# A change to a kernel

A Trainium2 kernel in Tile for eight cores. Each change is traced through the code before it is run; then its result is given, and at the end why.

## The inputs

From the reference program:

~~~python
kernel_name = 'mk_adaln_d1_jaxref_r8_658952'
_drawn_inputs = setup_float32
def setup_float32(seed: int=0):
    np.random.seed(seed)
    _w = jnp.asarray
    def _L0_attn_setup():
        import jax, jax.numpy as jnp
        import numpy as np
        D = 128
        key = jax.random.key(0)
        k0, k1, k2, k3 = jax.random.split(key, 4)
        x = jax.random.normal(k0, (4, 256, D), dtype=jnp.float32)
        Wk = jax.random.normal(k1, (D, D), dtype=jnp.float32) * 0.02
        Wq = jax.random.normal(k2, (D, D), dtype=jnp.float32) * 0.02
        Wv = jax.random.normal(k3, (D, D), dtype=jnp.float32) * 0.02
        return {'x': x, 'Wk': Wk, 'Wq': Wq, 'Wv': Wv}
    _L0_attn_in = _L0_attn_setup()
    def _L0_ffn_setup():
        import jax, jax.numpy as jnp
        import numpy as np
        B, S, H, E, K = (2, 128, 128, 8, 2)
        F = 4 * H
        key = jax.random.key(0)
        ks = jax.random.split(key, 8)
        std = 0.02
        return {'x': jax.random.normal(ks[0], (B, S, H), jnp.float32), 'gate_w': jax.random.normal(ks[1], (E, H), jnp.float32) * (std / np.sqrt(H)), 'gate_bias': jnp.zeros((E,), jnp.float32), 'Wu': jax.random.normal(ks[2], (E, F, H), jnp.float32) * std, 'bu': jnp.zeros((E, F), jnp.float32), 'Wd': jax.random.normal(ks[3], (E, H, F), jnp.float32) * std, 'bd': jnp.zeros((E, H), jnp.float32), 'sWu': jax.random.normal(ks[4], (F, H), jnp.float32) * std, 'sbu': jnp.zeros((F,), jnp.float32), 'sWd': jax.random.normal(ks[5], (H, F), jnp.float32) * std, 'sbd': jnp.zeros((H,), jnp.float32)}
    _L0_ffn_in = _L0_ffn_setup()
    _L0_c = _w((lambda *s: np.random.randn(*s).astype(np.float32) * 0.05)(2, 128))
    _L0_wmod = _w((lambda *s: np.random.randn(*s).astype(np.float32) * 0.05)(128, 6 * 128) * 128 ** (-0.5))
    _d = {'L0_attn_x': _L0_attn_in['x'], 'L0_attn_Wk': _L0_attn_in['Wk'], 'L0_attn_Wq': _L0_attn_in['Wq'], 'L0_attn_Wv': _L0_attn_in['Wv'], 'L0_ffn_gate_w': _L0_ffn_in['gate_w'], 'L0_ffn_gate_bias': _L0_ffn_in['gate_bias'], 'L0_ffn_Wu': _L0_ffn_in['Wu'], 'L0_ffn_bu': _L0_ffn_in['bu'], 'L0_ffn_Wd': _L0_ffn_in['Wd'], 'L0_ffn_bd': _L0_ffn_in['bd'], 'L0_ffn_sWu': _L0_ffn_in['sWu'], 'L0_ffn_sbu': _L0_ffn_in['sbu'], 'L0_ffn_sWd': _L0_ffn_in['sWd'], 'L0_ffn_sbd': _L0_ffn_in['sbd'], 'L0_c': _L0_c, 'L0_wmod': _L0_wmod}
    _x0 = _d['L0_attn_x']
    _d['L0_attn_x'] = jax.random.normal(jax.random.fold_in(jax.random.key(0), 1), (2, 2048, 128), dtype=_x0.dtype)
    del _x0
    return _d
def setup_float32(seed=0):
    import zlib
    import numpy as np
    out = dict(_drawn_inputs(seed))
    spreads = {'L0_ffn_gate_bias': (0.0, 0.352),
     'L0_ffn_bu': (0.0, 0.8),
     'L0_ffn_bd': (0.0, 0.467),
     'L0_ffn_sbu': (0.0, 0.8),
     'L0_ffn_sbd': (0.0, 2.0)}
    factors = {'L0_attn_Wk': 8.0,
     'L0_attn_Wq': 8.0,
     'L0_attn_Wv': 8.0,
     'L0_ffn_gate_w': 5.202,
     'L0_ffn_Wu': 6.016,
     'L0_ffn_Wd': 5.437,
     'L0_ffn_sWu': 8.0,
     'L0_ffn_sWd': 8.0,
     'L0_c': 2.695,
     'L0_wmod': 2.765}
    for name, (base, spread) in spreads.items():
        noise = np.random.default_rng([zlib.crc32(name.encode()), seed]).standard_normal(out[name].shape)
        drawn = base * np.exp(spread * noise) if base else spread * noise
        out[name] = jnp.asarray(drawn.astype(out[name].dtype))
    for name, factor in factors.items():
        out[name] = (out[name] * factor).astype(out[name].dtype)
    return out
def setup_inputs():
    return {k: jnp.asarray(v).astype(jnp.bfloat16) for k, v in setup_float32(0).items()}
~~~

## The kernel

This version passes the check below.

~~~python
import numpy as np
import ml_dtypes
import concourse.bass as bass
from concourse import mybir
from contextlib import ExitStack
BF = mybir.dt.bfloat16
F32 = mybir.dt.float32
I32 = mybir.dt.int32
ALU = mybir.AluOpType
ACTF = mybir.ActivationFunctionType
AX = mybir.AxisListType
NEG = -1e30
def input_shard_spec():
    eight = ("core_a", "core_b", "hbm")
    return {
        "L0_attn_x": ("core_a", None, None),
        "L0_c": ("core_a", None),
        "L0_ffn_Wu": (eight, None, None),
        "L0_ffn_Wd": (eight, None, None),
    }
def _mask_table():
    def tok(i):
        return 256 * (i // 2) + 2 * np.arange(128) + (i % 2)
    t = np.zeros((4, 2, 128, 4, 128), np.float32)
    for j in range(4):
        q = tok(j)
        for i in range(4):
            bad = tok(i)[:, None] > q[None, :]
            t[j, 0, :, i, :] = np.where(bad, NEG, 0.0)
            t[j, 1, :, i, :] = np.where(bad.T, NEG, 0.0)
    return t.reshape(4, 2, 128, 512).astype(ml_dtypes.bfloat16)
def kernel(tc, ins, outs):
    nc = tc.nc
    x = ins["L0_attn_x"][0]
    out = outs[0]
    G8 = [list(range(8))]
    masks = nc.inline_tensor(_mask_table(), name="mask_table")
    with ExitStack() as es:
        cp = es.enter_context(tc.tile_pool(name="cp", bufs=1))
        wp = es.enter_context(tc.tile_pool(name="wp", bufs=3))
        psA = es.enter_context(tc.psum_pool(name="psA", bufs=3))
        psB = es.enter_context(tc.psum_pool(name="psB", bufs=3))
        psO = es.enter_context(tc.psum_pool(name="psO", bufs=2))
        ET = mybir.EngineType
        ALL = {ET.PE, ET.Activation, ET.DVE, ET.Pool, ET.SP}
        manual = ExitStack()
        manual.enter_context(tc.manual_schedule(engines=ALL))
        ident = cp.tile([128, 128], BF, name="ident")
        nc.gpsimd.memset(ident[:], 0.0)
        nc.gpsimd.affine_select(
            out=ident[:], in_=ident[:], compare_op=ALU.not_equal, fill=1.0, base=0,
            pattern=[[-1, 128]], channel_multiplier=1,
        )
        epsT = cp.tile([128, 1], F32, name="epsT")
        nc.gpsimd.memset(epsT[:], 1e-5)
        identP = cp.tile([128, 128], BF, name="identP")
        nc.gpsimd.tensor_scalar(identP[:], ident[:], -1.0 / 128.0, None, ALU.add)
        cT = cp.tile([128, 1], BF, name="cT")
        xg = [cp.tile([128, 4, 128], BF, name=f"xg{g}") for g in range(4)]
        wmod = cp.tile([128, 768], BF, name="wmod")
        wqkv = cp.tile([128, 3, 128], BF, name="wqkv")
        def load_x(eng, g):
            eng.dma_start(
                out=xg[g][:].rearrange("p (b u) d -> p b u d", u=2),
                in_=x[512 * g : 512 * (g + 1), :].rearrange("(b p u) d -> p b u d", p=128, u=2),
            )
        nc.scalar.preload_act_table_set("natural_log_exp_and_others")
        nc.scalar.dma_start(out=cT[:], in_=ins["L0_c"].rearrange("o d -> d o"))
        nc.scalar.dma_start(out=wmod[:], in_=ins["L0_wmod"][:, :])
        nc.scalar.dma_start(out=wqkv[:, 0], in_=ins["L0_attn_Wq"][:, :])
        pid = nc.sync.partition_id()
        jp = pid % 4
        xqb = cp.tile([128, 4, 128], BF, name="xqb")
        nc.sync.dma_start(
            out=xqb[:],
            in_=x[:, :].rearrange("(s b p u) d -> b u p s d", s=4, b=2, u=2)[bass.ds(jp // 2, 1), bass.ds(jp % 2, 1)].rearrange(
                "b u p s d -> (b u p) s d"
            ),
        )
        load_x(nc.sync, 0)
        load_x(nc.sync, 1)
        nc.sync.dma_start(out=wqkv[:, 1], in_=ins["L0_attn_Wk"][:, :])
        mk = cp.tile([128, 512], BF, name="mk")
        nc.sync.dma_start(out=mk[:], in_=masks[bass.ds(jp, 1), 0, :, :].rearrange("o p f -> (o p) f"))
        load_x(nc.sync, 2)
        wun = cp.tile([128, 4, 128], BF, name="wun")
        nc.sync.dma_start(out=wun[:], in_=ins["L0_ffn_Wu"][0].rearrange("(n p) d -> p n d", p=128))
        wdn = cp.tile([128, 512], BF, name="wdn")
        nc.sync.dma_start(out=wdn[:], in_=ins["L0_ffn_Wd"][0])
        load_x(nc.sync, 3)
        swun = cp.tile([128, 4, 128], BF, name="swun")
        nc.sync.dma_start(out=swun[:], in_=ins["L0_ffn_sWu"][:, :].rearrange("(n p) d -> p n d", p=128))
        swdn = cp.tile([128, 512], BF, name="swdn")
        nc.sync.dma_start(out=swdn[:], in_=ins["L0_ffn_sWd"][:, :])
        mkq = cp.tile([128, 512], BF, name="mkq")
        nc.sync.dma_start(out=mkq[:], in_=masks[bass.ds(jp, 1), 1, :, :].rearrange("o p f -> (o p) f"))
        nc.gpsimd.dma_start(out=wqkv[:, 2], in_=ins["L0_attn_Wv"][:, :])
        misc = cp.tile([44, 128], BF, name="misc")
        nc.gpsimd.dma_start(out=misc[0:32, :], in_=ins["L0_ffn_bu"][:, :].rearrange("e (n p) -> (e n) p", p=128))
        nc.gpsimd.dma_start(out=misc[32:36, :], in_=ins["L0_ffn_sbu"][:].rearrange("(n p) -> n p", p=128))
        nc.gpsimd.dma_start(out=misc[36:44, :], in_=ins["L0_ffn_gate_w"][:, :])
        bd9 = cp.tile([9, 128], BF, name="bd9")
        nc.gpsimd.dma_start(out=bd9[0:8, :], in_=ins["L0_ffn_bd"][:, :])
        nc.gpsimd.dma_start(out=bd9[8:9, :], in_=ins["L0_ffn_sbd"][:].unsqueeze(0))
        gbias = cp.tile([128, 8], BF, name="gbias")
        nc.gpsimd.dma_start(out=gbias[:], in_=ins["L0_ffn_gate_bias"][:].unsqueeze(0).to_broadcast([128, 8]))
        ident32 = cp.tile([128, 128], F32, name="ident32")
        nc.gpsimd.tensor_copy(ident32[:], ident[:])
        wt = cp.tile([128, 4, 9], F32, name="wt")
        nc.gpsimd.memset(wt[:, :, 8:9], 0.1)
        def stats(src, pairs, name):
            t = cp.tile([128, pairs, 6], F32, name=f"st_{name}")
            for b in range(pairs):
                nc.vector.bn_stats(t[:, b], src(b).rearrange("p u d -> p d u"))
            return t
        def rstd(t, pairs, name):
            r = cp.tile([128, pairs, 2], F32, name=f"rs_{name}")
            nc.scalar.activation(r[:], t[:, :, 2::3], ACTF.Ln, scale=1.0 / 128.0, bias=epsT[:])
            nc.scalar.activation(r[:], r[:], ACTF.Exp, scale=-0.5)
            return r
        def normalise(eng, dst, src, st, rs, i):
            b, u = divmod(i, 2)
            eng.tensor_scalar(dst, src, st[:, b, 1 + 3 * u : 2 + 3 * u], rs[:, b, u : u + 1], ALU.subtract, ALU.mult)
        wz = cp.tile([128, 512], BF, name="wz")
        nc.vector.memset(wz[:], 0.0)
        pwarm = psA.tile([128, 512], F32, name="pwarm", tag="a")
        def warm(n, w=128):
            for _ in range(n):
                nc.tensor.matmul(pwarm[:, 0:w], lhsT=wz[:, 0:128], rhs=wz[:, 0:w], start=True, stop=True)
        xT = [cp.tile([128, 512], BF, name=f"xT{g}") for g in range(4)]
        V = [cp.tile([128, 4, 129], BF, name=f"V{g}") for g in range(4)]
        for g in range(4):
            nc.vector.memset(V[g][:, :, 128:129], 1.0)
        st = [None] * 4
        rs = [None] * 4
        def kstats(g):
            st[g] = stats(lambda b: xg[g][:, 2 * b : 2 * b + 2, :], 2, f"k{g}")
        def tr4(src):
            pz = psB.tile([128, 512], BF, name="pz", tag="b")
            for i in range(4):
                nc.tensor.transpose(pz[:, i * 128 : (i + 1) * 128], src[:, i], ident[:])
            return pz
        def trw(up, dn):
            pt = psB.tile([128, 1024], BF, name="pt", tag="b")
            for n in range(4):
                nc.tensor.transpose(pt[:, n * 128 : (n + 1) * 128], up[:, n, :], ident[:])
            for n in range(4):
                nc.tensor.transpose(pt[:, 512 + n * 128 : 512 + (n + 1) * 128], dn[:, n * 128 : (n + 1) * 128], ident[:])
            return pt
        ee = cp.tile([128, 3], F32, name="ee")
        warm(7, 512)
        nc.scalar.activation(ee[:, 0:1], cT[:], ACTF.Exp, scale=-1.0)
        nc.vector.tensor_scalar(ee[:, 1:2], ee[:, 0:1], 1.0, None, ALU.add)
        nc.vector.reciprocal(ee[:, 2:3], ee[:, 1:2])
        sc = cp.tile([128, 1], BF, name="sc")
        nc.vector.tensor_tensor(sc[:], ee[:, 2:3], cT[:], ALU.mult)
        sc2 = cp.tile([128, 128], BF, name="sc2")
        nc.vector.tensor_scalar(sc2[:], sc[:].to_broadcast([128, 128]), 2.0, None, ALU.mult)
        pc = psB.tile([128, 8], F32, name="pc", tag="b")
        for n, idx in enumerate((1, 0, 3, 4)):
            nc.tensor.matmul(pc[:, n : n + 1], lhsT=wmod[:, idx * 128 : (idx + 1) * 128], rhs=sc[:], start=True, stop=True)
        mods = cp.tile([128, 4], F32, name="mods")
        nc.vector.tensor_scalar(mods[:, 0:4:3], pc[:, 0:4:3], 1.0, None, ALU.add)
        nc.vector.tensor_copy(mods[:, 1:3], pc[:, 1:3])
        pg = psB.tile([128, 256], F32, name="pg", tag="b")
        nc.tensor.matmul(pg[:, 0:128], lhsT=sc2[:], rhs=wmod[:, 256:384], start=True, stop=True)
        nc.tensor.matmul(pg[:, 128:256], lhsT=sc2[:], rhs=wmod[:, 640:768], start=True, stop=True)
        warm(5)
        TP = cp.tile([128, 128], BF, name="TP")
        nc.vector.tensor_scalar(TP[:], identP[:], mods[:, 0:1], None, ALU.mult)
        sab = cp.tile([128, 128], BF, name="sab")
        nc.gpsimd.tensor_copy(sab[:], mods[:, 1:2].to_broadcast([128, 128]))
        stq = stats(lambda b: xqb[:, 2 * b : 2 * b + 2, :], 2, "q")
        rsq = rstd(stq, 2, "q")
        pw = psB.tile([128, 512], F32, name="pw", tag="b")
        nc.tensor.matmul(pw[:, 0:128], lhsT=wqkv[:, 0], rhs=TP[:], start=True, stop=True)
        nc.tensor.matmul(pw[:, 128:256], lhsT=wqkv[:, 1], rhs=TP[:], start=True, stop=True)
        nc.tensor.matmul(pw[:, 256:257], lhsT=wqkv[:, 0], rhs=sab[:, 0:1], start=True, stop=True)
        AA = cp.tile([128, 257], BF, name="AA")
        nc.scalar.copy(AA[:], pw[:, 0:257])
        gab = cp.tile([128, 256], F32, name="gab")
        gsg = cp.tile([128, 256], F32, name="gsg")
        ga2 = cp.tile([128, 256], F32, name="ga2")
        pgs = cp.tile([128, 256], F32, name="pgs")
        nc.vector.tensor_copy(pgs[:], pg[:])
        nc.vector.scalar_tensor_tensor(ga2[:, 0:128], pgs[:, 0:128], -1.0, pgs[:, 0:128], ALU.mult, ALU.max)
        nc.vector.tensor_scalar(gsg[:, 0:128], pgs[:, 0:128], 0.0, 0.5, ALU.is_ge, ALU.subtract)
        nc.vector.scalar_tensor_tensor(gab[:, 0:128], ga2[:, 0:128], 0.5, gsg[:, 0:128], ALU.max, ALU.mult)
        pM = psB.tile([128, 132], F32, name="pM", tag="b")
        nc.tensor.matmul(pM[:, 0:128], lhsT=AA[:, 0:128], rhs=AA[:, 128:256], start=True, stop=True)
        nc.tensor.matmul(pM[:, 128:129], lhsT=AA[:, 128:256], rhs=AA[:, 256:257], start=True, stop=True)
        M = cp.tile([128, 128], BF, name="M")
        m0 = cp.tile([128, 1], F32, name="m0")
        warm(3)
        pzx0 = tr4(xg[0])
        warm(6)
        zq = cp.tile([128, 4, 128], BF, name="zq")
        for i in range(4):
            r = rsq[:, i // 2, i % 2 : i % 2 + 1]
            if i == 3:
                nc.scalar.mul(zq[:, i], xqb[:, i], r)
            else:
                nc.vector.tensor_scalar(zq[:, i], xqb[:, i], r, None, ALU.mult)
        nc.scalar.mul(M[:], pM[:, 0:128], 1.0 / np.sqrt(128.0))
        nc.scalar.mul(m0[:], pM[:, 128:129], 1.0 / np.sqrt(128.0))
        pwv = psB.tile([128, 256], F32, name="pwv", tag="b")
        nc.tensor.matmul(pwv[:, 0:128], lhsT=TP[:], rhs=wqkv[:, 2], start=True, stop=True)
        nc.tensor.matmul(pwv[:, 128:256], lhsT=sab[:], rhs=wqkv[:, 2], start=True, stop=True)
        pzq = tr4(zq)
        kstats(0)
        zqT = cp.tile([128, 512], BF, name="zqT")
        nc.vector.tensor_copy(zqT[:], pzq[:])
        nc.scalar.copy(xT[0][:], pzx0[:])
        rs[0] = rstd(st[0], 2, "k0")
        WV = cp.tile([128, 128], BF, name="WV")
        nc.vector.tensor_tensor(WV[:], pwv[:, 0:128], gab[:, 0:128], ALU.mult)
        cst = cp.tile([128, 128], F32, name="cst")
        nc.vector.tensor_tensor(cst[:], pwv[:, 128:256], gab[:, 0:128], ALU.mult)
        warm(8)
        pG = psB.tile([128, 512], F32, name="pG", tag="b")
        nc.tensor.matmul(pG[:], lhsT=M[:], rhs=zqT[:], start=True, stop=True)
        G = cp.tile([128, 512], BF, name="G")
        nc.scalar.activation(G[:], pG[:], ACTF.Identity, bias=m0[:])
        xqc = cp.tile([128, 4, 128], F32, name="xqc")
        for s in range(4):
            nc.gpsimd.tensor_tensor(xqc[:, s], xqb[:, s], cst[:], ALU.add)
        nc.gpsimd.tensor_scalar(gsg[:, 128:256], pgs[:, 128:256], 0.0, 0.5, ALU.is_ge, ALU.subtract)
        nc.gpsimd.tensor_tensor(ga2[:, 128:256], pgs[:, 128:256], gsg[:, 128:256], ALU.mult)
        nc.gpsimd.tensor_scalar(ga2[:, 128:256], ga2[:, 128:256], 0.25, 2.0, ALU.max, ALU.mult)
        nc.gpsimd.tensor_tensor(gab[:, 128:256], ga2[:, 128:256], gsg[:, 128:256], ALU.mult)
        def values(g):
            pv_ = psB.tile([128, 4, 128], F32, name="pv_", tag="b")
            for i in range(4):
                nc.tensor.matmul(pv_[:, i], lhsT=xT[g][:, i * 128 : (i + 1) * 128], rhs=WV[:], start=True, stop=True)
            return pv_
        def values_out(g, pv_):
            nc.vector.tensor_tensor(
                V[g][:, :, 0:128], pv_[:], rs[g][:].rearrange("p b u -> p (b u)").unsqueeze(2).to_broadcast([128, 4, 128]), ALU.mult
            )
        poA = psO.tile([128, 2, 129], F32, name="poA", tag="o")
        poB = psO.tile([128, 2, 129], F32, name="poB", tag="o")
        def scores(ps, g, i, W):
            blk = slice(i * 128, (i + 1) * 128)
            nc.tensor.matmul(ps[:, 0:128], lhsT=ident[:], rhs=mk[:, blk], start=True, stop=False)
            nc.tensor.matmul(ps[:, 0:128], lhsT=xT[g][:, blk], rhs=G[:, g * 128 : (g + 1) * 128], start=False, stop=True)
            if W > 128:
                nc.tensor.matmul(ps[:, 128:W], lhsT=xT[g][:, blk], rhs=G[:, (g + 1) * 128 : 512], start=True, stop=True)
        def pv(g, i, pT):
            first, last = (g == 0 and i == 0), i == 3
            for s in range(g, 4):
                po, c = (poA if s < 2 else poB), s % 2
                nc.tensor.matmul(
                    po[:, c], lhsT=pT[:, (s - g) * 128 : (s - g + 1) * 128], rhs=V[g][:, i],
                    start=first and c == 0, stop=(s == g and last and c == 1),
                )
        h2T = cp.tile([128, 512], BF, name="h2T")
        h2T32 = cp.tile([128, 512], F32, name="h2T32")
        x2 = cp.tile([128, 4, 128], F32, name="x2")
        lg = cp.tile([128, 4, 8], F32, name="lg")
        rl = cp.tile([128, 4], F32, name="rl")
        check = []
        sel = cp.tile([128, 4, 8], F32, name="sel")
        bad = cp.tile([128, 4], BF, name="bad")
        def denominators(po, sl):
            good = cp.tile([128, 2], F32, name=f"good{sl.start}")
            nc.vector.tensor_scalar(good[:], po[:, :, 128], 1e-30, None, ALU.is_ge)
            nc.vector.scalar_tensor_tensor(good[:], po[:, :, 128], 1e30, good[:], ALU.is_le, ALU.mult)
            nc.vector.tensor_scalar(bad[:, sl], good[:], -1.0, 1.0, ALU.mult, ALU.add)
        def after(po, h):
            sl = slice(2 * h, 2 * h + 2)
            nc.vector.reciprocal(rl[:, sl], po[:, :, 128])
            check.append(lambda: denominators(po, sl))
            for k in range(2):
                nc.vector.scalar_tensor_tensor(x2[:, 2 * h + k], po[:, k, 0:128], rl[:, 2 * h + k : 2 * h + k + 1], xqc[:, 2 * h + k], ALU.mult, ALU.add)
            st2 = stats(lambda b: x2[:, sl, :], 1, f"x2{h}")
            yield
            rs2 = rstd(st2, 1, f"x2{h}")
            if h == 1:
                dum = cp.tile([128, 2], F32, name="dum")
                nc.scalar.activation(dum[:], rs2[:, 0], ACTF.Gelu)
            yield
            z2 = cp.tile([128, 2, 128], F32, name=f"zz{h}")
            pz2 = [psB.tile([128, 128], F32, name="pz2", tag="b") for k in range(2)]
            for k in range(2):
                normalise(nc.vector, z2[:, k], x2[:, 2 * h + k], st2, rs2, k)
                nc.tensor.transpose(pz2[k][:], z2[:, k], ident32[:])
            for k in range(2):
                c = slice(128 * (2 * h + k), 128 * (2 * h + k + 1))
                nc.vector.tensor_scalar(h2T32[:, c], pz2[k][:], mods[:, 3:4], mods[:, 2:3], ALU.mult, ALU.add)
                (nc.vector.tensor_copy if h == 0 else nc.scalar.copy)(h2T[:, c], h2T32[:, c])
            yield
            pl = psB.tile([128, 2, 8], F32, name="pl", tag="b")
            for k in range(2):
                c = slice(128 * (2 * h + k), 128 * (2 * h + k + 1))
                nc.tensor.matmul(pl[:, k], lhsT=h2T32[:, c], rhs=mT[:, 36:44], start=True, stop=True)
            nc.vector.tensor_tensor(lg[:, sl], pl[:], gbias[:].unsqueeze(1).to_broadcast([128, 2, 8]), ALU.add)
            for k in range(2):
                nc.vector.max(m8[:, 2 * h + k], lg[:, 2 * h + k])
            yield
        m8 = cp.tile([128, 4, 8], F32, name="m8")
        mine = cp.tile([128, 1024], BF, name="mine")
        every = cp.tile([128, 8, 1024], BF, name="every")
        shw = cp.tile([128, 1024], BF, name="shw")
        mT = cp.tile([128, 44], F32, name="mT")
        units = [(g, i) for g in range(4) for i in range(4)]
        pss = {}
        pts = {}
        def unit_scores(n):
            g, i = units[n]
            pss[n] = psA.tile([128, 512], F32, name="ps", tag="a")
            scores(pss[n], g, i, 128 * (4 - g))
        def unit_exp(n):
            g, i = units[n]
            W = 128 * (4 - g)
            pts[n] = wp.tile([128, 512], BF, name="pT", tag="pT", bufs=8)
            nc.scalar.activation(pts[n][:, 0:W], pss[n][:, 0:W], ACTF.Exp, scale=rs[g][:, i // 2, i % 2 : i % 2 + 1])
        def unit_pv(n):
            pv(*units[n], pts[n])
        def unit(n, lag=3):
            if n < 16:
                unit_scores(n)
                unit_exp(n)
            if n >= lag:
                unit_pv(n - lag)
        A = after(poA, 0)
        B = after(poB, 1)
        unit(0)
        kstats(1)
        pz1 = tr4(xg[1])
        nc.vector.tensor_copy(xT[1][:], pz1[:])
        unit(1)
        pv0 = values(0)
        values_out(0, pv0)
        rs[1] = rstd(st[1], 2, "k1")
        unit(2)
        pv1 = values(1)
        kstats(2)
        rs[2] = rstd(st[2], 2, "k2")
        unit(3)
        values_out(1, pv1)
        pz2_ = tr4(xg[2])
        nc.vector.tensor_copy(xT[2][:], pz2_[:])
        unit(4)
        kstats(3)
        rs[3] = rstd(st[3], 2, "k3")
        ptm = trw(wun, wdn)
        nc.vector.tensor_copy(mine[:], ptm[:])
        with tc.collective(replica_groups=G8, shared_outs=[every[:]], sems=1) as cc:
            (recv,) = cc.sems
            inc = cc.remote_dma_broadcast_einops(every[:], mine[:], remote_sem=recv, repeat="R p f -> S p R f")
            cc.wait_inc(recv, inc, acquire=[every[:]])
        unit(5)
        pv2 = values(2)
        values_out(2, pv2)
        unit(6)
        pz3 = tr4(xg[3])
        nc.vector.tensor_copy(xT[3][:], pz3[:])
        unit(7)
        pv3 = values(3)
        values_out(3, pv3)
        unit(8)
        unit(9)
        pm = psB.tile([128, 48], BF, name="pm", tag="b")
        nc.tensor.transpose(pm[:, 0:44], misc[0:44, :], ident[0:44, 0:44])
        nc.vector.tensor_copy(mT[:], pm[:, 0:44])
        unit(10)
        next(A)
        next(A)
        unit(11)
        unit(12)
        pts_ = trw(swun, swdn)
        nc.vector.tensor_copy(shw[:, 0:512], pts_[:, 0:512])
        nc.vector.tensor_scalar(shw[:, 512:1024], pts_[:, 512:1024], 0.1, None, ALU.mult)
        unit(13)
        unit(14)
        unit(15)
        unit(16)
        unit(17)
        next(A)
        unit(18)
        next(B)
        warm(6, 512)
        next(B)
        next(A)
        warm(3, 512)
        next(B)
        a1s = {}
        def up(key, W, bias, c0=0, n=512):
            a1 = wp.tile([128, 4, 512], BF, name="a1", tag="a1")
            for k in range(4):
                pu = psA.tile([128, 512], F32, name="pu", tag="a")
                nc.tensor.matmul(pu[:, 0:n], lhsT=W[:, k * 128 : (k + 1) * 128], rhs=h2T[:, c0 : c0 + n], start=True, stop=True)
                nc.scalar.activation(a1[:, k, 0:n], pu[:, 0:n], ACTF.Gelu, bias=bias[:, k : k + 1])
            a1s[key] = a1
        def down(key, W, slots=4, extra=None):
            a1 = a1s.pop(key)
            py = psO.tile([128, 4, 128], F32, name="py", tag="o")
            for s in range(slots):
                for n in range(4):
                    nc.tensor.matmul(
                        py[:, s], lhsT=a1[:, n, s * 128 : (s + 1) * 128], rhs=W[:, 512 + n * 128 : 512 + (n + 1) * 128],
                        start=(n == 0), stop=(n == 3 and extra is None),
                    )
                if extra is not None:
                    nc.tensor.matmul(py[:, s], lhsT=extra[:, s * 128 : (s + 1) * 128], rhs=bd9[:], start=False, stop=True)
            return py
        acc = cp.tile([128, 4, 128], F32, name="acc")
        th = cp.tile([128, 4, 8], F32, name="th")
        sm = cp.tile([128, 4], F32, name="sm")
        wb = cp.tile([128, 4, 9], BF, name="wb")
        wT = cp.tile([9, 512], BF, name="wT")
        def weights():
            nc.vector.tensor_tensor(sel[:], lg[:], m8[:, :, 1:2].to_broadcast([128, 4, 8]), ALU.is_ge)
            nc.vector.scalar_tensor_tensor(th[:], th[:], 1.0, sel[:], ALU.add, ALU.mult)
            nc.vector.tensor_reduce(sm[:], th[:], AX.X, ALU.add)
            nc.vector.tensor_scalar(sm[:], sm[:], 2e-6, None, ALU.add)
            nc.vector.reciprocal(sm[:], sm[:])
            nc.vector.tensor_tensor(wt[:, :, 0:8], th[:], sm[:].unsqueeze(2).to_broadcast([128, 4, 8]), ALU.mult)
            nc.vector.tensor_copy(wb[:], wt[:])
            pwt = psB.tile([9, 512], BF, name="pwt", tag="b")
            for s in range(4):
                nc.tensor.transpose(pwt[:, s * 128 : (s + 1) * 128], wb[:, s], ident[:])
            nc.vector.tensor_copy(wT[:], pwt[:])
        def accumulate(py, wc):
            for s in range(4):
                nc.vector.scalar_tensor_tensor(acc[:, s], py[:, s], wc[:, s : s + 1], acc[:, s], ALU.mult, ALU.add)
        def W_of(e):
            return shw if e == 8 else every[:, e, :]
        def bias_of(e):
            return mT[:, 4 * e : 4 * e + 4]
        nbad = cp.tile([1, 1], I32, name="nbad")
        onesc = cp.tile([128, 1], BF, name="onesc")
        nc.vector.memset(onesc[:], 1.0)
        up(8, shw, bias_of(8))
        next(B)
        nc.scalar.activation(th[:], lg[:], ACTF.Tanh, scale=0.5)
        up(0, W_of(0), bias_of(0))
        for f in check:
            f()
        weights()
        pn = psB.tile([1, 4], F32, name="pn", tag="b")
        nc.tensor.matmul(pn[:], lhsT=onesc[:], rhs=bad[:], start=True, stop=True)
        nc.vector.tensor_reduce(nbad[:], pn[:], AX.X, ALU.max)
        pysh = down(8, shw, extra=wT)
        nc.vector.tensor_copy(acc[:], pysh[:])
        gbB = cp.tile([128, 128], BF, name="gbB")
        W1 = cp.tile([128, 1024], BF, name="W1")
        wc1 = cp.tile([128, 4], F32, name="wc1")
        for e in range(1, 7):
            up(e, W_of(e), bias_of(e))
            accumulate(down(e - 1, W_of(e - 1)), wt[:, :, e - 1])
            if e == 1:
                nc.vector.tensor_copy(gbB[:], gab[:, 128:256])
                nc.vector.tensor_copy(wc1[:], wt[:, :, 7])
            if e == 2:
                nc.vector.tensor_copy(W1[:, 0:512], every[:, 7, 0:512])
                nc.vector.tensor_tensor(
                    W1[:, 512:1024].rearrange("p (n h) -> p n h", h=128), every[:, 7, 512:1024].rearrange("p (n h) -> p n h", h=128),
                    gbB[:].unsqueeze(1).to_broadcast([128, 4, 128]), ALU.mult,
                )
        b1 = bias_of(7)
        accumulate(down(6, W_of(6)), wt[:, :, 6])
        manual.close()
        def slow():
            sp = cp
            zfT = []
            for g in range(4):
                zf = wp.tile([128, 4, 128], BF, name="zf", tag="zf")
                for i in range(4):
                    normalise(nc.vector, zf[:, i], xg[g][:, i], st[g], rs[g], i)
                pz = tr4(zf)
                t = sp.tile([128, 512], BF, name=f"zfT{g}")
                nc.vector.tensor_copy(t[:], pz[:])
                zfT.append(t)
            one = sp.tile([1, 128], BF, name="one")
            nc.vector.memset(one[:], 1.0)
            for s in range(4):
                Gs = G[:, s * 128 : (s + 1) * 128]
                mx = wp.tile([128, 4], F32, name="mx", tag="mx")
                for g in range(s + 1):
                    ps = psA.tile([128, 512], F32, name="ps", tag="a")
                    nc.tensor.matmul(ps[:], lhsT=Gs, rhs=zfT[g][:], start=True, stop=(g != s))
                    if g == s:
                        nc.tensor.matmul(ps[:], lhsT=ident[:], rhs=mkq[:], start=False, stop=True)
                    nc.vector.reduce_max(mx[:, g : g + 1], ps[:], AX.X)
                negm = wp.tile([128, 1], BF, name="negm", tag="negm")
                nc.vector.tensor_reduce(negm[:], mx[:, 0 : s + 1], AX.X, ALU.max, negate=True)
                pr = psB.tile([1, 128], F32, name="pr", tag="b")
                nc.tensor.matmul(pr[:], lhsT=negm[:], rhs=ident[:], start=True, stop=True)
                nrow = wp.tile([1, 128], BF, name="nrow", tag="nrow")
                nc.vector.tensor_copy(nrow[:], pr[:])
                po = psO.tile([128, 129], F32, name="po", tag="o")
                for g in range(s + 1):
                    for i in range(4):
                        blk = slice(i * 128, (i + 1) * 128)
                        ps = psA.tile([128, 512], F32, name="ps", tag="a")
                        nc.tensor.matmul(ps[:, 0:128], lhsT=zfT[g][:, blk], rhs=Gs, start=True, stop=False)
                        if g == s:
                            nc.tensor.matmul(ps[:, 0:128], lhsT=ident[:], rhs=mk[:, blk], start=False, stop=False)
                        nc.tensor.matmul(ps[:, 0:128], lhsT=one[:], rhs=nrow[:], start=False, stop=True)
                        pT = wp.tile([128, 512], BF, name="pT", tag="pT", bufs=8)
                        nc.scalar.activation(pT[:, 0:128], ps[:, 0:128], ACTF.Exp)
                        nc.tensor.matmul(po[:], lhsT=pT[:, 0:128], rhs=V[g][:, i], start=(g == 0 and i == 0), stop=(g == s and i == 3))
                nc.vector.reciprocal(rl[:, s : s + 1], po[:, 128:129])
                nc.vector.scalar_tensor_tensor(x2[:, s], po[:, 0:128], rl[:, s : s + 1], xqc[:, s], ALU.mult, ALU.add)
            for h in range(2):
                st2 = stats(lambda b: x2[:, 2 * h : 2 * h + 2, :], 1, f"slow{h}")
                rs2 = rstd(st2, 1, f"slow{h}")
                for k in range(2):
                    s = 2 * h + k
                    z2 = wp.tile([128, 128], F32, name="sz2", tag="sz2")
                    normalise(nc.vector, z2[:], x2[:, s], st2, rs2, k)
                    pz = psB.tile([128, 128], F32, name="spz", tag="b")
                    nc.tensor.transpose(pz[:], z2[:], ident32[:])
                    c = slice(s * 128, (s + 1) * 128)
                    nc.vector.tensor_scalar(h2T32[:, c], pz[:], mods[:, 3:4], mods[:, 2:3], ALU.mult, ALU.add)
                    nc.vector.tensor_copy(h2T[:, c], h2T32[:, c])
                    pl = psB.tile([128, 8], F32, name="spl", tag="b")
                    nc.tensor.matmul(pl[:], lhsT=h2T32[:, c], rhs=mT[:, 36:44], start=True, stop=True)
                    nc.vector.tensor_tensor(lg[:, s], pl[:], gbias[:], ALU.add)
                nc.vector.max(m8[:, 2 * h], lg[:, 2 * h])
                nc.vector.max(m8[:, 2 * h + 1], lg[:, 2 * h + 1])
            nc.scalar.activation(th[:], lg[:], ACTF.Tanh, scale=0.5)
            weights()
            for e in [8] + list(range(8)):
                up(e, W_of(e), bias_of(e))
                py = down(e, W_of(e), extra=wT if e == 8 else None)
                if e == 8:
                    nc.vector.tensor_copy(acc[:], py[:])
                else:
                    accumulate(py, wt[:, :, e])
            nc.vector.memset(wc1[:], 0.0)
        nb = nc.values_load(nbad[0:1, 0:1], min_val=0, max_val=512, skip_runtime_bounds_check_because="a count of at most 512 queries")
        with tc.If(nb > 0, preferred_fallthrough_block=False):
            slow()
        manual = ExitStack()
        manual.enter_context(tc.manual_schedule(engines={ET.PE, ET.Activation, ET.DVE}))
        gbc = gab[:, 128:256].unsqueeze(1).to_broadcast([128, 2, 128])
        res = [cp.tile([128, 2, 128], BF, name=f"res{h}") for h in range(2)]
        full = [cp.tile([128, 2, 8, 128], BF, name=f"full{h}") for h in range(2)]
        for h in range(2):
            up(f"half{h}", W1, b1, 256 * h, 256)
            sl = slice(2 * h, 2 * h + 2)
            nc.vector.tensor_tensor(acc[:, sl], acc[:, sl], gbc, ALU.mult)
            nc.vector.tensor_tensor(acc[:, sl], acc[:, sl], x2[:, sl], ALU.add)
        for h in range(2):
            py = down(f"half{h}", W1, 2)
            for k in range(2):
                s = 2 * h + k
                nc.vector.scalar_tensor_tensor(res[h][:, k], py[:, k], wc1[:, s : s + 1], acc[:, s], ALU.mult, ALU.add)
        manual.close()
        with tc.collective(replica_groups=G8, shared_outs=[full[0][:], full[1][:]], sems=2) as cc:
            incs = [
                cc.remote_dma_broadcast_einops(full[h][:], res[h][:], remote_sem=cc.sems[h], repeat="R p s d -> S p s R d")
                for h in range(2)
            ]
            for h in range(2):
                cc.wait_inc(cc.sems[h], incs[h], acquire=[full[h][:]])
        for h in range(2):
            for b in range(2):
                for k in range(2):
                    s = 2 * h + k
                    eng = nc.sync if k == 0 else nc.scalar
                    eng.dma_start(
                        out=out[b, 512 * s : 512 * (s + 1), :].rearrange("(k p u) d -> p k u d", p=128, u=2),
                        in_=full[h][:, k, b * 4 : (b + 1) * 4, :].rearrange("p (k u) d -> p k u d", u=2),
                    )
~~~

## The check

Each version is built for the chip and then run in the instruction-level simulator with its race detector on. The run must end, and the outputs must be finite and agree with the reference within bounds. A version can fail by a data race, a semaphore race, a deadlock, NaN or inf, wrong values, a read of memory that it has not written, or a refusal by the build. The simulator fills memory that was never written with NaN and refuses most reads of bytes that still belong to an earlier tile. Tile gives a tile its slot at its first write; tiles of one tag take their slots in the order in which the code first writes them, while other ready work may be reordered; a deadlock over slots is found when the kernel is built.

## Change 1, to the kernel above

~~~diff
--- before.py
+++ after.py
@@ -258,20 +258,19 @@
         x2 = cp.tile([128, 4, 128], F32, name="x2")
         lg = cp.tile([128, 4, 8], F32, name="lg")
         rl = cp.tile([128, 4], F32, name="rl")
-        check = []
-        sel = cp.tile([128, 4, 8], F32, name="sel")
         bad = cp.tile([128, 4], BF, name="bad")
-        def denominators(po, sl):
-            good = cp.tile([128, 2], F32, name=f"good{sl.start}")
-            nc.vector.tensor_scalar(good[:], po[:, :, 128], 1e-30, None, ALU.is_ge)
-            nc.vector.scalar_tensor_tensor(good[:], po[:, :, 128], 1e30, good[:], ALU.is_le, ALU.mult)
-            nc.vector.tensor_scalar(bad[:, sl], good[:], -1.0, 1.0, ALU.mult, ALU.add)
+        good = cp.tile([128, 4], F32, name="good")
+        nbad = cp.tile([1, 1], I32, name="nbad")
+        onesc = cp.tile([128, 1], BF, name="onesc")
+        nc.vector.memset(onesc[:], 1.0)
         def after(po, h):
             sl = slice(2 * h, 2 * h + 2)
             nc.vector.reciprocal(rl[:, sl], po[:, :, 128])
-            check.append(lambda: denominators(po, sl))
-            for k in range(2):
-                nc.vector.scalar_tensor_tensor(x2[:, 2 * h + k], po[:, k, 0:128], rl[:, 2 * h + k : 2 * h + k + 1], xqc[:, 2 * h + k], ALU.mult, ALU.add)
+            nc.vector.tensor_scalar(good[:, sl], po[:, :, 128], 1e-30, None, ALU.is_ge)
+            nc.vector.scalar_tensor_tensor(x2[:, 2 * h], po[:, 0, 0:128], rl[:, 2 * h : 2 * h + 1], xqc[:, 2 * h], ALU.mult, ALU.add)
+            nc.vector.scalar_tensor_tensor(good[:, sl], po[:, :, 128], 1e30, good[:, sl], ALU.is_le, ALU.mult)
+            nc.vector.scalar_tensor_tensor(x2[:, 2 * h + 1], po[:, 1, 0:128], rl[:, 2 * h + 1 : 2 * h + 2], xqc[:, 2 * h + 1], ALU.mult, ALU.add)
+            nc.vector.tensor_scalar(bad[:, sl], good[:, sl], -1.0, 1.0, ALU.mult, ALU.add)
             st2 = stats(lambda b: x2[:, sl, :], 1, f"x2{h}")
             yield
             rs2 = rstd(st2, 1, f"x2{h}")
@@ -289,6 +288,8 @@
                 nc.vector.tensor_scalar(h2T32[:, c], pz2[k][:], mods[:, 3:4], mods[:, 2:3], ALU.mult, ALU.add)
                 (nc.vector.tensor_copy if h == 0 else nc.scalar.copy)(h2T[:, c], h2T32[:, c])
             yield
+        def gate(h):
+            sl = slice(2 * h, 2 * h + 2)
             pl = psB.tile([128, 2, 8], F32, name="pl", tag="b")
             for k in range(2):
                 c = slice(128 * (2 * h + k), 128 * (2 * h + k + 1))
@@ -296,7 +297,6 @@
             nc.vector.tensor_tensor(lg[:, sl], pl[:], gbias[:].unsqueeze(1).to_broadcast([128, 2, 8]), ALU.add)
             for k in range(2):
                 nc.vector.max(m8[:, 2 * h + k], lg[:, 2 * h + k])
-            yield
         m8 = cp.tile([128, 4, 8], F32, name="m8")
         mine = cp.tile([128, 1024], BF, name="mine")
         every = cp.tile([128, 8, 1024], BF, name="every")
@@ -368,111 +368,34 @@
         next(A)
         unit(11)
         unit(12)
-        pts_ = trw(swun, swdn)
-        nc.vector.tensor_copy(shw[:, 0:512], pts_[:, 0:512])
-        nc.vector.tensor_scalar(shw[:, 512:1024], pts_[:, 512:1024], 0.1, None, ALU.mult)
         unit(13)
         unit(14)
         unit(15)
+        next(A)
         unit(16)
         unit(17)
-        next(A)
         unit(18)
         next(B)
+        pts_ = trw(swun, swdn)
+        pn = psB.tile([1, 4], F32, name="pn", tag="b")
+        nc.tensor.matmul(pn[:], lhsT=onesc[:], rhs=bad[:], start=True, stop=True)
+        nc.vector.tensor_copy(shw[:, 0:512], pts_[:, 0:512])
+        nc.vector.tensor_reduce(nbad[:], pn[:], AX.X, ALU.max)
         warm(6, 512)
         next(B)
-        next(A)
-        warm(3, 512)
         next(B)
-        a1s = {}
-        def up(key, W, bias, c0=0, n=512):
-            a1 = wp.tile([128, 4, 512], BF, name="a1", tag="a1")
-            for k in range(4):
-                pu = psA.tile([128, 512], F32, name="pu", tag="a")
-                nc.tensor.matmul(pu[:, 0:n], lhsT=W[:, k * 128 : (k + 1) * 128], rhs=h2T[:, c0 : c0 + n], start=True, stop=True)
-                nc.scalar.activation(a1[:, k, 0:n], pu[:, 0:n], ACTF.Gelu, bias=bias[:, k : k + 1])
-            a1s[key] = a1
-        def down(key, W, slots=4, extra=None):
-            a1 = a1s.pop(key)
-            py = psO.tile([128, 4, 128], F32, name="py", tag="o")
-            for s in range(slots):
-                for n in range(4):
-                    nc.tensor.matmul(
-                        py[:, s], lhsT=a1[:, n, s * 128 : (s + 1) * 128], rhs=W[:, 512 + n * 128 : 512 + (n + 1) * 128],
-                        start=(n == 0), stop=(n == 3 and extra is None),
-                    )
-                if extra is not None:
-                    nc.tensor.matmul(py[:, s], lhsT=extra[:, s * 128 : (s + 1) * 128], rhs=bd9[:], start=False, stop=True)
-            return py
-        acc = cp.tile([128, 4, 128], F32, name="acc")
-        th = cp.tile([128, 4, 8], F32, name="th")
-        sm = cp.tile([128, 4], F32, name="sm")
-        wb = cp.tile([128, 4, 9], BF, name="wb")
-        wT = cp.tile([9, 512], BF, name="wT")
-        def weights():
-            nc.vector.tensor_tensor(sel[:], lg[:], m8[:, :, 1:2].to_broadcast([128, 4, 8]), ALU.is_ge)
-            nc.vector.scalar_tensor_tensor(th[:], th[:], 1.0, sel[:], ALU.add, ALU.mult)
-            nc.vector.tensor_reduce(sm[:], th[:], AX.X, ALU.add)
-            nc.vector.tensor_scalar(sm[:], sm[:], 2e-6, None, ALU.add)
-            nc.vector.reciprocal(sm[:], sm[:])
-            nc.vector.tensor_tensor(wt[:, :, 0:8], th[:], sm[:].unsqueeze(2).to_broadcast([128, 4, 8]), ALU.mult)
-            nc.vector.tensor_copy(wb[:], wt[:])
-            pwt = psB.tile([9, 512], BF, name="pwt", tag="b")
-            for s in range(4):
-                nc.tensor.transpose(pwt[:, s * 128 : (s + 1) * 128], wb[:, s], ident[:])
-            nc.vector.tensor_copy(wT[:], pwt[:])
-        def accumulate(py, wc):
-            for s in range(4):
-                nc.vector.scalar_tensor_tensor(acc[:, s], py[:, s], wc[:, s : s + 1], acc[:, s], ALU.mult, ALU.add)
-        def W_of(e):
-            return shw if e == 8 else every[:, e, :]
-        def bias_of(e):
-            return mT[:, 4 * e : 4 * e + 4]
-        nbad = cp.tile([1, 1], I32, name="nbad")
-        onesc = cp.tile([128, 1], BF, name="onesc")
-        nc.vector.memset(onesc[:], 1.0)
-        up(8, shw, bias_of(8))
-        next(B)
-        nc.scalar.activation(th[:], lg[:], ACTF.Tanh, scale=0.5)
-        up(0, W_of(0), bias_of(0))
-        for f in check:
-            f()
-        weights()
-        pn = psB.tile([1, 4], F32, name="pn", tag="b")
-        nc.tensor.matmul(pn[:], lhsT=onesc[:], rhs=bad[:], start=True, stop=True)
-        nc.vector.tensor_reduce(nbad[:], pn[:], AX.X, ALU.max)
-        pysh = down(8, shw, extra=wT)
-        nc.vector.tensor_copy(acc[:], pysh[:])
-        gbB = cp.tile([128, 128], BF, name="gbB")
-        W1 = cp.tile([128, 1024], BF, name="W1")
-        wc1 = cp.tile([128, 4], F32, name="wc1")
-        for e in range(1, 7):
-            up(e, W_of(e), bias_of(e))
-            accumulate(down(e - 1, W_of(e - 1)), wt[:, :, e - 1])
-            if e == 1:
-                nc.vector.tensor_copy(gbB[:], gab[:, 128:256])
-                nc.vector.tensor_copy(wc1[:], wt[:, :, 7])
-            if e == 2:
-                nc.vector.tensor_copy(W1[:, 0:512], every[:, 7, 0:512])
-                nc.vector.tensor_tensor(
-                    W1[:, 512:1024].rearrange("p (n h) -> p n h", h=128), every[:, 7, 512:1024].rearrange("p (n h) -> p n h", h=128),
-                    gbB[:].unsqueeze(1).to_broadcast([128, 4, 128]), ALU.mult,
-                )
-        b1 = bias_of(7)
-        accumulate(down(6, W_of(6)), wt[:, :, 6])
         manual.close()
         def slow():
-            sp = cp
             zfT = []
             for g in range(4):
                 zf = wp.tile([128, 4, 128], BF, name="zf", tag="zf")
                 for i in range(4):
                     normalise(nc.vector, zf[:, i], xg[g][:, i], st[g], rs[g], i)
                 pz = tr4(zf)
-                t = sp.tile([128, 512], BF, name=f"zfT{g}")
+                t = cp.tile([128, 512], BF, name=f"zfT{g}")
                 nc.vector.tensor_copy(t[:], pz[:])
                 zfT.append(t)
-            one = sp.tile([1, 128], BF, name="one")
+            one = cp.tile([1, 128], BF, name="one")
             nc.vector.memset(one[:], 1.0)
             for s in range(4):
                 Gs = G[:, s * 128 : (s + 1) * 128]
@@ -515,35 +438,95 @@
                     c = slice(s * 128, (s + 1) * 128)
                     nc.vector.tensor_scalar(h2T32[:, c], pz[:], mods[:, 3:4], mods[:, 2:3], ALU.mult, ALU.add)
                     nc.vector.tensor_copy(h2T[:, c], h2T32[:, c])
-                    pl = psB.tile([128, 8], F32, name="spl", tag="b")
-                    nc.tensor.matmul(pl[:], lhsT=h2T32[:, c], rhs=mT[:, 36:44], start=True, stop=True)
-                    nc.vector.tensor_tensor(lg[:, s], pl[:], gbias[:], ALU.add)
-                nc.vector.max(m8[:, 2 * h], lg[:, 2 * h])
-                nc.vector.max(m8[:, 2 * h + 1], lg[:, 2 * h + 1])
-            nc.scalar.activation(th[:], lg[:], ACTF.Tanh, scale=0.5)
-            weights()
-            for e in [8] + list(range(8)):
-                up(e, W_of(e), bias_of(e))
-                py = down(e, W_of(e), extra=wT if e == 8 else None)
-                if e == 8:
-                    nc.vector.tensor_copy(acc[:], py[:])
-                else:
-                    accumulate(py, wt[:, :, e])
-            nc.vector.memset(wc1[:], 0.0)
         nb = nc.values_load(nbad[0:1, 0:1], min_val=0, max_val=512, skip_runtime_bounds_check_because="a count of at most 512 queries")
         with tc.If(nb > 0, preferred_fallthrough_block=False):
             slow()
         manual = ExitStack()
-        manual.enter_context(tc.manual_schedule(engines={ET.PE, ET.Activation, ET.DVE}))
+        manual.enter_context(tc.manual_schedule(engines=ALL))
+        a1s = {}
+        def up(key, W, bias, c0=0, n=512):
+            a1 = wp.tile([128, 4, 512], BF, name="a1", tag="a1")
+            for k in range(4):
+                pu = psA.tile([128, 512], F32, name="pu", tag="a")
+                nc.tensor.matmul(pu[:, 0:n], lhsT=W[:, k * 128 : (k + 1) * 128], rhs=h2T[:, c0 : c0 + n], start=True, stop=True)
+                nc.scalar.activation(a1[:, k, 0:n], pu[:, 0:n], ACTF.Gelu, bias=bias[:, k : k + 1])
+            a1s[key] = a1
+        def down(key, W, slots=4):
+            a1 = a1s.pop(key)
+            py = psO.tile([128, 4, 128], F32, name="py", tag="o")
+            for s in range(slots):
+                for n in range(4):
+                    nc.tensor.matmul(
+                        py[:, s], lhsT=a1[:, n, s * 128 : (s + 1) * 128], rhs=W[:, 512 + n * 128 : 512 + (n + 1) * 128],
+                        start=(n == 0), stop=(n == 3),
+                    )
+            return py
+        acc = cp.tile([128, 4, 128], F32, name="acc")
+        th = cp.tile([128, 4, 8], F32, name="th")
+        sel = cp.tile([128, 4, 8], F32, name="sel")
+        sm = cp.tile([128, 4], F32, name="sm")
+        wb = cp.tile([128, 4, 9], BF, name="wb")
+        wT = cp.tile([9, 512], BF, name="wT")
+        def weights():
+            nc.vector.tensor_tensor(sel[:], lg[:], m8[:, :, 1:2].to_broadcast([128, 4, 8]), ALU.is_ge)
+            nc.vector.scalar_tensor_tensor(th[:], th[:], 1.0, sel[:], ALU.add, ALU.mult)
+            nc.vector.tensor_reduce(sm[:], th[:], AX.X, ALU.add)
+            nc.vector.tensor_scalar(sm[:], sm[:], 2e-6, None, ALU.add)
+            nc.vector.reciprocal(sm[:], sm[:])
+            nc.vector.tensor_tensor(wt[:, :, 0:8], th[:], sm[:].unsqueeze(2).to_broadcast([128, 4, 8]), ALU.mult)
+            nc.vector.tensor_copy(wb[:], wt[:])
+        def weights_bd():
+            pwt = psB.tile([9, 512], BF, name="pwt", tag="b")
+            for s in range(4):
+                nc.tensor.transpose(pwt[:, s * 128 : (s + 1) * 128], wb[:, s], ident[:])
+            nc.vector.tensor_copy(wT[:], pwt[:])
+            pbd = psB.tile([128, 4, 128], F32, name="pbd", tag="b")
+            for s in range(4):
+                nc.tensor.matmul(pbd[:, s], lhsT=wT[:, s * 128 : (s + 1) * 128], rhs=bd9[:], start=True, stop=True)
+            return pbd
+        def accumulate(py, wc):
+            for s in range(4):
+                nc.vector.scalar_tensor_tensor(acc[:, s], py[:, s], wc[:, s : s + 1], acc[:, s], ALU.mult, ALU.add)
+        def W_of(e):
+            return shw if e == 8 else every[:, e, :]
+        def bias_of(e):
+            return mT[:, 4 * e : 4 * e + 4]
+        up(8, shw, bias_of(8))
+        gate(1)
+        gate(0)
+        nc.vector.tensor_scalar(shw[:, 512:1024], pts_[:, 512:1024], 0.1, None, ALU.mult)
+        nc.scalar.activation(th[:], lg[:], ACTF.Tanh, scale=0.5)
+        up(0, W_of(0), bias_of(0))
+        weights()
+        nc.vector.tensor_copy(acc[:], down(8, shw)[:])
+        gbB = cp.tile([128, 128], BF, name="gbB")
+        W1 = cp.tile([128, 1024], BF, name="W1")
+        wc1 = wt[:, :, 7]
+        b1 = bias_of(7)
+        for e in range(1, 7):
+            up(e, W_of(e), bias_of(e))
+            if e == 1:
+                pbd = weights_bd()
+            accumulate(down(e - 1, W_of(e - 1)), wt[:, :, e - 1])
+            if e == 1:
+                nc.vector.tensor_tensor(acc[:], acc[:], pbd[:], ALU.add)
+                nc.vector.tensor_copy(gbB[:], gab[:, 128:256])
+            if e == 2:
+                nc.vector.tensor_copy(W1[:, 0:512], every[:, 7, 0:512])
+                nc.vector.tensor_tensor(
+                    W1[:, 512:1024].rearrange("p (n h) -> p n h", h=128), every[:, 7, 512:1024].rearrange("p (n h) -> p n h", h=128),
+                    gbB[:].unsqueeze(1).to_broadcast([128, 4, 128]), ALU.mult,
+                )
         gbc = gab[:, 128:256].unsqueeze(1).to_broadcast([128, 2, 128])
         res = [cp.tile([128, 2, 128], BF, name=f"res{h}") for h in range(2)]
         full = [cp.tile([128, 2, 8, 128], BF, name=f"full{h}") for h in range(2)]
+        up("half0", W1, b1, 0, 256)
+        accumulate(down(6, W_of(6)), wt[:, :, 6])
+        up("half1", W1, b1, 256, 256)
         for h in range(2):
-            up(f"half{h}", W1, b1, 256 * h, 256)
             sl = slice(2 * h, 2 * h + 2)
             nc.vector.tensor_tensor(acc[:, sl], acc[:, sl], gbc, ALU.mult)
             nc.vector.tensor_tensor(acc[:, sl], acc[:, sl], x2[:, sl], ALU.add)
-        for h in range(2):
             py = down(f"half{h}", W1, 2)
             for k in range(2):
                 s = 2 * h + k
~~~

### Trace

1. Hunks in order.
 - Hunk 1: `check`, `denominators` and the early `sel` go. `good` [128,4], `nbad`, `onesc` and its memset move up. `after` computes `good` and `bad` inline.
 - Hunks 2 and 3: the logits part of `after` becomes `gate(h)` (tag "b" tile `pl`); `after` now has three yields.
 - Hunk 4: `trw(swun, swdn)` moves behind the first `next(B)`; `pn` follows it on tag "b"; only `shw[:, 0:512]` is copied there. The third `next(A)` moves before `unit(16)`. `up`, `down`, `weights` and the expert loop leave. `slow` uses `cp` directly.
 - Hunk 5: `slow` loses gate and experts. The whole expert part now follows the `tc.If`, under `manual_schedule(engines=ALL)`. `weights_bd` adds `pwt` and `pbd` on tag "b"; `down` loses `extra`; `wc1` becomes a view of `wt`; the half-tile tail is reordered.

2. Generator trips. `A` is advanced twice after `unit(10)` and once before `unit(16)`: three. `B` is advanced after `unit(18)`, after `warm(6, 512)`, and once more: three. With three `yield` statements, each third call ends at the last yield, so no StopIteration.

3. Are po tiles finished when `after` reads them? `unit(10)` issues `unit_pv(7)`, unit (1,3). Slots s<2 take only g=0 and g=1, so poA is closed there. `unit(18)` issues `unit_pv(15)`, the last write of poB. The third step of `A` reads x2 and statistics, not po, so moving it ahead of `unit(16)` removes nothing it needs.

4. Hunk 1 operands. `good[:, sl]` and `po[:, :, 128]` are both [128,2]. The `is_le` instruction takes one PSUM tensor, `po`, and one SBUF tensor, `good`; the Trainium skill's PSUM page limits VectorE to one PSUM tensor input, and that holds. `bad[:, 0:2]` comes from `A`, `bad[:, 2:4]` from `B`'s first step; `pn` reads all four columns after both. `onesc` is written by a memset long before. `nbad` is reduced from `pn` before `values_load`.

5. Slots of tag "b", three of them. Does the long life of `pts_` stall the pool? It is written after `next(B)` and last read by `nc.vector.tensor_scalar(shw[:, 512:1024], pts_[:, 512:1024], 0.1, ...)`, beyond the If. First writes in order: `pts_`, `pn`, B's `pz2[0]`, B's `pz2[1]`, the slow tiles, `pl`, `pl`, then that last read.
 - A strictly rotating slot would put `pz2[1]` on `pts_`'s bank and wait for a DVE instruction placed later: a cycle.
 - The passing code settles which rule holds. `pwarm` is on tag "a" with `bufs=3`, is written by `warm` until after `unit(18)`, and sixteen `ps` tiles pass meanwhile. Strict rotation would give the third `ps` the slot of `pwarm` and could never run. Slots therefore come from whichever are free.
 - So `pn` and `pz2[0]` take the two other slots; `pz2[1]` takes `pn`'s after `tensor_reduce(nbad)`, which precedes `B`'s third step on DVE. No cycle.

6. Same question inside the If and after it. In `slow`, `pz`, `pr` and `spz` are each read before the next tag "b" tile is needed; two free slots are enough while `pts_` sits in the third. After the If, `pl` of `gate(1)` and `pl` of `gate(0)` take two slots; both are read by DVE before the `shw` scaling. `pwt` comes later, when `pts_` is released. A bank of 2 KiB holds `pts_` (1024 bf16), `pbd` (512 fp32) and `pwt` (1 KiB). Each fits.

7. Tags "o" and "a". poA and poB have their last readers before the If. `slow` needs one `po` at a time. The tail needs one `py` at a time plus overlap: two slots. `pu` tiles are drained by Gelu in issue order over three slots.

8. `a1` slots, `bufs=3`. First trips: `up(8)`, `up(0)`, then `down(8)` frees one; `up(1)`, `down(0)`. Middle: `up(4)` with key 3 still open, `down(3)`. Last: `up(6)`, `down(5)`, `up("half0")`, `down(6)`, `up("half1")`, `down("half0")`, `down("half1")`. At most two keys are open. Half tiles write columns 0:256, and `down(..., 2)` reads s=0,1, columns 0:256. No unwritten column is read.

9. Order in the tail by engine, looking for a wait loop.
 - PE: up(8), gate(1), gate(0), up(0), down(8), up(1), pwt transposes, pbd, down(0).
 - DVE: gate adds and max, `shw` scaling, weights, acc copy, wT copy, accumulate(0), add pbd, gbB.
 - `down(8)` needs the `shw` scaling, which needs only `pts_`. The pwt transposes need `wb`, written in `weights`. `pbd` needs the wT copy, which comes before DVE waits for `down(0)`.
 - ACT: four Gelus, Tanh on `lg` (both gates issued), then Gelus of up(0). `weights` needs Tanh, and Tanh needs no later DVE work. No loop.

10. Accumulation flags. Does the second `start=True` in `pbd` harm the first? Each slot is one matmul with start and stop; the PSUM page says the first flag clears bits over the bank, not data, and nothing accumulates later. In `down`, four-matmul groups are completed one slot after another. Dropping `extra` only moves the stop to n=3.

11. Values. Old acc held shared output plus `wT`·`bd9`, row 8 being `sbd` times 0.1. New acc is `down(8)`, plus expert 0, plus `pbd` of the same product. `shw[:, 0:512]` is copied before `up(8)`; its second half is written before `down(8)`. `gate` writes `lg` and `m8` for both halves before Tanh and `sel`. Column 7 of `wt` is unchanged after `weights`, so the view replaces the copy.

12. The slow branch. Formerly it zeroed `wc1` because expert 7 was already summed. Now it only rewrites `x2`, `rl`, `h2T` and `h2T32`, and all later reads (`gate`, `up`, the `x2` add) come after the If. The zeroing would now be wrong and is indeed gone. After that branch ACT holds an Exp set where Gelu follows; the tables page says loads are placed per block, so the join's block gets its own.

13. Last part. `W1` is written at e=2 and read by `up("half0")`, after e=6. `accumulate(down(6))` precedes the multiplication by `gbc`; `res` then adds `py` times column 7, with the gate already folded into `W1`. `every` is acquired in the first collective, ahead of all readers.

14. Names: `sel`, `acc`, `wT` and `a1s` are defined after `slow`, whose body no longer uses them. `nbad` and `onesc` have one definition each. The SBUF change is bytes per partition.

15. Weighing: the riskiest access is `pts_` read across the If while two slots serve everything else; it closes by the long-lived `pwarm` proving free-slot allocation and by `tensor_reduce(nbad[:], pn[:], ...)` freeing a slot in time. No fault was found; the forecast is a pass, with some doubt left over a PSUM tile held across a conditional.

Verdict before the run: it passes the check (chance of passing: 84 in 100).

### Result

The version deadlocked.

~~~text
concourse.bass_interp.DeadlockException: Deadlock detected!
Tile pz_610 (needed by I-604, BassTileConditionalBlock from kernel.py::442) is waiting for a slot of tag 'b' of pool 'psB' (bufs=3); only 1 of that tag's slots is held (by pt_561), but this control-flow block can't start until as many are free as its body uses.
If the tiles on a line above must be live at the same time, raise bufs= for their tag or give some of them another tag.
Core 0, ins I-1029, InstMatmult from kernel.py::451 deadlocked waiting for instruction I-1001, InstTensorCopy from kernel.py::440 to complete in instruction I-1029
Core 0, ins I-1029, InstMatmult from kernel.py::451 deadlocked waiting for instruction I-1012, InstTensorCopy from kernel.py::440 to complete in instruction I-1029
Core 0, ins I-1029, InstMatmult from kernel.py::451 deadlocked waiting for instruction I-977, InstMatmult from kernel.py::420 to start in instruction I-1029
Core 0, ins I-1030, InstActivation from kernel.py::452 deadlocked waiting for instruction I-1029, InstMatmult from kernel.py::451 to complete in instruction I-1030
Core 0, ins I-1030, InstActivation from kernel.py::452 deadlocked waiting for instruction I-977, InstMatmult from kernel.py::420 to start in instruction I-1030
Core 0, ins I-1032, InstMatmult from kernel.py::451 deadlocked waiting for instruction
~~~

## Trying a fix

The message says that the block at I-604, which is the `tc.If`, waits for tag 'b' of `psB` on behalf of `pz_610`, while `pt_561` holds one of three slots. `pt_561` is the tile that `trw(swun, swdn)` returns as `pts_`. In the changed version its last reader, the 0.1 scaling of `pts_[:, 512:1024]`, stands behind the If. The body writes more than three tiles of tag 'b' (four `pz`, then `pr` and `spz`), so it asks for all three slots free before it starts. The scaling waits behind the block and the block waits for the scaling. Step 6 of the trace counted slots inside the body, but entry is the test. The waits of I-1029 and I-1030 follow from the block; the message is cut after them. This repair reads `pts_` for the last time before the If. Moving the scaling there keeps the deferred experts, and placing it after the last `next(B)` leaves the work of `B` ahead of it. No other tile of tags "a", "b", "o" or "pT" is read across the If.

~~~diff
--- before.py
+++ after.py
@@ -385,4 +385,5 @@
         next(B)
         next(B)
+        nc.vector.tensor_scalar(shw[:, 512:1024], pts_[:, 512:1024], 0.1, None, ALU.mult)
         manual.close()
         def slow():
@@ -495,5 +496,4 @@
         gate(1)
         gate(0)
-        nc.vector.tensor_scalar(shw[:, 512:1024], pts_[:, 512:1024], 0.1, None, ALU.mult)
         nc.scalar.activation(th[:], lg[:], ACTF.Tanh, scale=0.5)
         up(0, W_of(0), bias_of(0))
~~~

With the scaling before `manual.close()`, `pts_`, `pn` and both `pz2` tiles have all their readers ahead of the If, so three slots of tag "b" come free. Before that, `pz2[1]` still needs the slot of `pn`, which the earlier `nbad` reduce frees. `shw` lives in `cp` and `slow` does not write it, so `down(8)` reads the same values. What remains is a second fault hidden behind the block, in the reordered tail; its order and slot counts show none. Chance of passing: 90 in 100.

The patched version passed the check.

The pass confirms that `pts_`, a tag "b" tile read across the `tc.If`, was the only thing stopping this check; it does not test other placements, and the patched version was not run on a chip. The patch cures the fault and keeps the deferred experts and gates. It gives up only the scaling's place behind the block. By the code, directly behind the copy into `shw[:, 0:512]` would also do.

## Why change 1 failed

The message states the deciding rule: a control-flow block cannot start until as many slots of a tag are free as its body uses. In the kernel before the change, the same scaling stood just after its `trw`, with only the copy of the first half between them, well before the block. No tag "b" tile was then live across it, and this protected these lines.

On a chip. The build stops while the instructions are being ordered, so no program exists and nothing reaches a chip.

The trace in hindsight. Step 6 went wrong: "two free slots are enough while `pts_` sits in the third". It assumed that tiles inside the `If` claim slots one by one as in straight-line code, and tested only whether each is read before the next.

Step 5 fed the error by placing "the slow tiles" in a plain list of first writes. Its conclusion from `pwarm`, that a long-lived tile leaves the other slots usable, holds for straight-line code, but it says nothing about a block that needs all three slots free. `pwarm` itself is last written before the `tc.If` (by `warm(3, 512)` in the passing kernel, by `warm(6, 512)` after the change), so it is no precedent for a tile held across one. Step 9 repeats the gap: it says that the `shw` scaling "needs only `pts_`", but that scaling also stands behind the block, which cannot start. Step 15 rested its pass on that precedent, though it did name the right access as the riskiest.

The printed code showed the signs: `bufs=3`, a body with many `tag="b"` tiles, one tile straddling the `tc.If`, and a passing kernel in which none did. The patched version is again free of such a tile. The counts in steps 2, 3 and 8 stand.

To carry over. When a change moves a tile's last read past a `tc.If` and a dependency or a fixed order such as `manual_schedule` keeps it there, count that tile's slot as taken while the block starts, and check that the slots left cover what the body uses of the same tag (at most `bufs`), since the block needs them free before it begins.
